# A change to a kernel

A Trainium2 kernel in raw Bass. Each change is traced through the code before it is run; then its result is given, and at the end why.

## The inputs

The reference program's inputs, by name, type and shape:

~~~text
L0_attn_x: float32 [1, 8192, 512]
L0_attn_W_in: float32 [512, 1536]
L0_attn_b_in: float32 [1536]
L0_attn_short_w: float32 [1536, 3]
L0_attn_short_b: float32 [1536]
L0_attn_W1: float32 [3, 64]
L0_attn_b1: float32 [64]
L0_attn_f1: float32 [64]
L0_attn_W2: float32 [64, 64]
L0_attn_b2: float32 [64]
L0_attn_f2: float32 [64]
L0_attn_W3: float32 [64, 512]
L0_attn_b3: float32 [512]
L0_attn_filter_bias: float32 [512]
L0_attn_W_out: float32 [512, 512]
L0_attn_b_out: float32 [512]
L0_ffn_controller: float32 [512, 32, 4]
L0_ffn_f1: float32 [512, 32, 4, 32]
L0_ffn_bias: float32 [32, 4, 32]
L0_ffn_f2: float32 [32, 4, 32, 512]
~~~

## The kernel

This version passes the check below. Parts that the changes do not touch are left out, as marked.

~~~python
from contextlib import ExitStack
import concourse.bass as bass
import numpy as np
from concourse import mybir
ALU = mybir.AluOpType
ACT = mybir.ActivationFunctionType
AX = mybir.AxisListType
F32 = mybir.dt.float32
F32R = mybir.dt.float32r
ds = bass.ds
P = 128
L = 8192
D = 512
DT = D // P
# ... lines 15 to 24 left out
ES = 128
EF = 32
GT = 32
G = L // GT
NT = L // P
Q = ES // 4
EPS = 1e-5
AHEAD = 3
ONE = 1
# ... lines 34 to 65 left out
def pipelined(eng, count, body):
    def step(j, off):
        def at(lag):
            s, use = (off + lag) % 2, j + (off + lag) // 2
            return (s, use) if not isinstance(j, int) or 0 <= 2 * use + s < count else None
        body(at)
    for n in range(-4, 2):
        step(n // 2, n % 2)
    with eng.Fori(1, count // 2 - 2) as j:
        step(j, 0)
        step(j, 1)
    for n in range(count - 4, count + 1):
        step(n // 2, n % 2)
def front_tables(ctx, nc):
    def sb(name, shape, dt=F32):
        return ctx.enter_context(nc.sbuf_tensor("f_" + name, shape, dt))
    return {"fwd": sb("fwd", [P, 2, P]), "fwd_h": sb("fwd_h", [P, 2, 2 * N2]),
            "fwd_x": sb("fwd_x", [P, 2, N2]), "inv": sb("inv", [P, 2, 2, P]),
            "w_a": sb("w_a", [P, D], F32R), "w_b": sb("w_b", [HID + 3, D], F32R),
            "ones": [sb(f"ones_{n}", [P, 3 * N2], F32R) for n in ("high", "low")]}
def output_tables(ctx, nc):
    def sb(name, shape, dt=F32):
        return ctx.enter_context(nc.sbuf_tensor("t_" + name, shape, dt))
    return {"wout": [sb(f"wout_{n}", [P, DT, D], F32R) for n in ("high", "low")], "ctrl": sb("ctrl", [P, DT, ES]),
            "ident": sb("ident", [P, P]), "grow": sb("grow", [P, DT, P]), "grow_c": sb("grow_c", [P, DT, N2]),
            "fbias": sb("fbias", [P, DT]), "bout": sb("bout", [P, D]), "eps": sb("eps", [P, 1]),
            "idft": [sb(f"idft{s}", [P, 2, P]) for s in range(AHEAD)],
            "x0": [sb(f"x0{s}", [P, DT, P]) for s in range(AHEAD)], "x": [sb(f"x{s}", [P, D]) for s in range(AHEAD)]}
def front_phase(nc, sem, A, S, K, F):
# ... lines 95 to 98 left out
    with ExitStack() as ctx:
        def sb(name, shape, dt=F32):
            return ctx.enter_context(nc.sbuf_tensor("p_" + name, shape, dt))
        def ps(name, shape):
            return ctx.enter_context(nc.psum_tensor("p_" + name, shape, F32))
        ident = sb("ident", [P, P])
        win_s = [sb(f"win_{n}", [P, DT, 3 * D], F32R) for n in ("high", "low")]
# ... lines 106 to 110 left out
        shared, top = K, W * HC + 2 * J * D
        keep = sb("keep", [P, W, 2, N1 + 1])
        halo = [sb("halo0", [P, W, 2, N1])[:], shared[:, 0:W * HC].rearrange("p (w a n) -> p w a n", w=W, a=2)]
        vt = [shared[:, W * HC + s * J * D:W * HC + (s + 1) * J * D].rearrange("p (j d) -> p j d", j=J) for s in range(2)]
# ... lines 115 to 119 left out
        sout = [K[:, top + s * D:top + (s + 1) * D] for s in range(2)] + [sb(f"sout{s}", [P, D])[:] for s in range(2, NS)]
# ... lines 121 to 128 left out
        pz = [ps(f"ps{s}", [P, D]) for s in range(2)]
# ... lines 130 to 138 left out
        u_ps, t_ok, halo_ok, chain = (sem(f"p_{n}") for n in ("u_ps", "t_ok", "halo_ok", "chain"))
        v_ok, v_turned, vt_ok, s_ps, sout_ok = (sem(f"p_{n}") for n in ("v_ok", "v_turned", "vt_ok", "s_ps", "sout_ok"))
        arg_ps, arg2_ps, red_ok, red2_ok, h1_ok, h2_ok, f_chain, f_turned, ht_ok, h_ps, hs_ok = (
            sem(f"p_{n}") for n in ("arg_ps", "arg2_ps", "red_ok", "red2_ok", "h1_ok", "h2_ok", "f_chain", "f_turned",
                                    "ht_ok", "h_ps", "hs_ok"))
# ... lines 144 to 148 left out
        NW, NK, NF = 1, 6, 12
# ... lines 150 to 155 left out
        def at(x):
# ... lines 157 to 159 left out
        def _(sp):
# ... lines 161 to 174 left out
            def load_dft(i):
                if i >= 2:
                    sp.wait_ge(h_ps, ONE + i - 1)
# ... lines 178 to 180 left out
            for x in range(W):
                sp.dma_start(win[x], wd[:, :, at(x)]).then_inc(w_in[x], 16)
# ... lines 183 to 188 left out
            sp.dma_start(ident[:], A["ident"]).then_inc(consts, 16)
# ... lines 190 to 204 left out
            def load_filter_out():
                sp.wait_ge(x_low, ONE + NCH - 1)
                w3 = A["W3"].rearrange("h (a c) -> h a c", a=2)
                b3 = A["b3"].rearrange("(o a c) -> o a c", o=1, a=2).to_broadcast([3, 2, HC])
# ... lines 209 to 256 left out
        def _(pool):
            for g in range(1, NCH + 1):
                c = wide(g)
                pool.wait_ge(x_high, ONE + g + 1)
                if g >= 2:
                    pool.wait_ge(u_ps, ONE + (g - 1) * W)
                split_low(pool, xT_s[g % 2][1][:, :, c], xT[:, :, c], xT_s[g % 2][0][:, :, c]).then_inc(x_low, 1)
        @block.tensor
        def _(pe):
            def unit(g, x):
# ... lines 267 to 286 left out
                o.then_inc(u_ps, 1)
            def turn_v(m):
                pe.wait_ge(v_ok, ONE + m + 1)
                pe.wait_ge(vt_ok, ONE + m)
                for j in range(J):
                    o = pe.transpose(pv[:, j, :], t[2][m % 2][:, j * P:(j + 1) * P], ident[:])
                o.then_inc(v_turned, 1)
            def stage(i, x):
# ... lines 295 to 306 left out
                if x == STAGES - 1:
                    o.then_inc(h_ps, 1)
# ... lines 309 to 316 left out
            def filter_turn(i):
                pe.wait_ge(h2_ok, ONE + i + 1)
                pe.wait_ge(ht_ok, ONE + i)
                for b in range(2):
                    o = pe.transpose(pf[:, 1, b * P:(b + 1) * P], h2[:, b * P:(b + 1) * P], ident[:])
# ... lines 322 to 325 left out
            pe.wait_ge(f_in, ONE + 16 * NF)
# ... lines 327 to 342 left out
        def _(act):
            def high(g):
                c = wide(g)
                act.wait_ge(x_in, ONE + (g + 1) * 16)
                if g >= 2:
                    act.wait_ge(u_ps, ONE + (g - 1) * W)
# ... lines 349 to 355 left out
            def tap(i, x):
# ... lines 357 to 359 left out
                act.wait_ge(u_ps, ONE + W + n + 1)
                if m >= 2:
                    if r == 0:
                        act.wait_ge(x0_st[m % 2], ONE + m // 2 * 16)
                    elif r == 1:
# ... lines 365 to 367 left out
                if i == NCH - 1:
                    nc.scalar.activation(t[r][m % 2][:, HC:CH].rearrange("p (a n) -> p a n", a=2), keep[:, w, :, 1:N1 + 1],
                                         ACT.Identity, bias=tbias[:, w:w + 1], scale=taps[:, w, 2:3])
                c = wide(i + 1)
                nc.scalar.activation(t[r][m % 2][:, c], pu[(W + n) % 3][:, c], ACT.Identity, bias=tbias[:, w:w + 1],
# ... lines 373 to 391 left out
            def high_w(x):
                act.wait_ge(w_in[x], ONE + 16)
                split_high(nc.scalar.copy, win_s[0][:, :, at(x)], win[x]).then_inc(w_high, 1)
# ... lines 395 to 397 left out
            for x in range(W):
# ... lines 399 to 402 left out
                act.wait_ge(u_ps, ONE + x + 1)
                keep_halo(0, x)
            act.wait_ge(ready, ONE + 2)
            for i in range(NCH + 1):
# ... lines 407 to 411 left out
                for x in range(W):
# ... lines 413 to 425 left out
                    elif i >= 2 and x == 0:
# ... lines 427 to 430 left out
        def _(dve):
# ... lines 432 to 435 left out
            for x in range(W):
                dve.wait_ge(w_high, ONE + x + 1)
                split_low(dve, win_s[1][:, :, at(x)], win[x], win_s[0][:, :, at(x)]).then_inc(w_low, 1)
            dve.wait_ge(consts, ONE + 16 * NK)
            step = Steps(dve, bias_step)
            step(dve.tensor_tensor(tsum[:], taps[:, :, 0], taps[:, :, 1], ALU.add))
            step(dve.tensor_tensor(tsum[:], tsum[:], taps[:, :, 2], ALU.add))
            step(dve.tensor_tensor(tbias[:], bin_[:], tsum[:], ALU.mult))
            dve.tensor_tensor(tbias[:], tbias[:], sbias[:], ALU.add).then_inc(ready, 1)
            step(dve.tensor_scalar(nbin[:], bin_[:], -1.0, None, ALU.mult))
            dve.wait_ge(bias_step, ONE + 4)
            dve.tensor_copy(keep[:, :, :, 0],
                            nbin[:].rearrange("p (w a) -> p w a", a=1).to_broadcast([P, W, 2])).then_inc(ready, 1)
            dve.wait_ge(ready, ONE + 2)
            dve.wait_ge(f_in, ONE + 16 * NF)
# ... lines 451 to 455 left out
            def angles(i, n):
# ... lines 457 to 460 left out
                elif i:
# ... lines 462 to 464 left out
                step = Steps(dve, f_chain, (2 * i + n) * 6)
                step(dve.tensor_scalar(arg[:], pf[:, 0, :], par[:, b:b + 1], par[:, f:f + 1], ALU.add, ALU.mult))
                step(dve.tensor_scalar(turns[:], arg[:], float(1 / (2 * np.pi)), magic, ALU.mult, ALU.add))
                step(dve.tensor_scalar(turns[:], turns[:], magic, None, ALU.subtract))
                for c in (c1, c2, c3):
                    step(dve.scalar_tensor_tensor(arg[:], turns[:], -c, arg[:], ALU.mult, ALU.add))
                dve.tensor_scalar(red[:], arg[:], pi, -pi, ALU.min, ALU.max).then_inc((red_ok, red2_ok)[n], 1)
            def taps_add(i, x):
# ... lines 473 to 475 left out
                T, U, B = t[r][m % 2], pu[(W + n) % 3], halo_of(i)
                base = m * PER + 4 * r
                def add(c, src, tap):
                    to = T[:, c].rearrange("p (a n) -> p a n", n=N1)
                    return dve.scalar_tensor_tensor(to, src.rearrange("p (a n) -> p a n", n=N1) if len(src.shape) == 2 else src,
                                                    taps[:, w, tap:tap + 1], to, ALU.mult, ALU.add)
                dve.wait_ge(t_ok, ONE + n + 1)
                known = 2 * N1 if i == NCH - 1 else 3 * N1
                if i == NCH - 1:
                    add(slice(3 * N1, CH), keep[:, w, 0:1, 1:N1 + 1], 1).then_inc(saved_ok, 1)
                add(slice(0, N1), B[:, w, 1:2, :], 1).then_inc(chain, 1)
                if i + 1 < NCH:
                    dve.wait_ge(halo_ok, ONE + W + n + 1)
                add(slice(N1, N1 + known), U[:, 0:known], 1).then_inc(chain, 1)
# ... lines 490 to 492 left out
                add(slice(HC, CH), U[:, 0:HC], 0).then_inc(chain, 1)
                add(slice(0, HC), B[:, w, :, :], 0).then_inc(chain, 1)
            def gate(m):
                i, k, q = m // DT, m % DT, m % 2
                dve.wait_ge(chain, ONE + m * PER + 12)
                dve.scalar_tensor_tensor(t[2][q][:], t[2][q][:], damp_c[:, k, i:i + 1], t[1][q][:], ALU.mult, ALU.mult
                                         ).then_inc(chain, 1)
                dve.wait_ge(chain, ONE + m * PER + 13)
                dve.tensor_tensor(t[2][q][:], t[2][q][:], damp[:, k, :], ALU.mult).then_inc(v_ok, 1)
            def keep_ht(i):
                dve.wait_ge(f_turned, ONE + i + 1)
                if i >= 2:
                    dve.wait_ge(h_ps, ONE + i - 1)
                dve.tensor_copy(ht[i % 2][:].rearrange("p b h j -> p (b h j)"), pf[:, 1, :]).then_inc(ht_ok, 1)
            def keep_hs(i):
                dve.wait_ge(h_ps, ONE + i + 1)
                if i >= 2:
                    dve.wait_ge(hs_st[i % 2], ONE + i // 2 * 32)
                dve.tensor_copy(hs[i % 2][:], p_h[:].rearrange("p (j a) h -> p j a h", a=1).to_broadcast(
# ... lines 512 to 535 left out
def frequency_phase(nc, sem, A, S, F, O):
    PAIRS = SLOTS // 2
    NA, NH, NV, NG, NY, NT2, NZ = 4, 3, 4, 3, 3, 2, 3
    B = N2
    LAG = 2
    with ExitStack() as ctx:
        def sb(name, shape, dt=F32):
            return ctx.enter_context(nc.sbuf_tensor("q_" + name, shape, dt))
# ... lines 544 to 546 left out
        wout = sb("wout", [P, DT, D])
        av = [sb(f"av{s}", [P, 2, D]) for s in range(NA)]
# ... lines 549 to 551 left out
        v = [sb(f"v{s}", [P, 2, D]) for s in range(NV)]
        y = [sb(f"y{s}", [P, 2, D]) for s in range(NY)]
        y2 = [sb(f"y2{s}", [P, 2, D]) for s in range(NT2)]
        z = [sb(f"z{s}", [P, 2, D]) for s in range(NZ)]
        pv = [ps(f"pv{s}", [P, D]) for s in range(2)]
        ph = ps("ph", [P, 3, 2, B])
        pg = [ps(f"pg{r}", [P, D]) for r in range(NG)]
        pz = [ps(f"pz{s}", [P, D]) for s in range(2)]
        carried, tiles_in, w_in, w_high, w_low = (sem(f"q_{n}") for n in ("carried", "tiles_in", "w_in", "w_high", "w_low"))
        v_ps, v_ok, h_ps, h_high, h_ok, g_ps, g_used, y_ok, z_ps, z_ok = (sem(f"q_{n}") for n in (
            "v_ps", "v_ok", "h_ps", "h_high", "h_ok", "g_ps", "g_used", "y_ok", "z_ps", "z_ok"))
# ... lines 563 to 580 left out
        def _(sp):
            def load(p):
                s = p % NA
                if p >= NA:
                    sp.wait_ge(v_ps, ONE + 2 * (p - NA) + 2)
                    sp.wait_ge(h_ps, ONE + p - NA + 1)
# ... lines 587 to 608 left out
            for p in range(-2, PAIRS + LAG):
# ... lines 610 to 622 left out
                if p == PAIRS // 4:
# ... lines 624 to 627 left out
                    sp.dma_start(O["bout"][:], A["b_out"].rearrange("(a d) -> a d", a=1).to_broadcast([P, D])
                                 ).then_inc(carried, 16)
                    sp.dma_start(O["ctrl"][:], A["ffn_controller"].rearrange("(k p) e -> p k e", p=P)).then_inc(carried, 16)
                    sp.dma_start(O["ident"][:], A["ident"]).then_inc(carried, 16)
# ... lines 632 to 636 left out
        def _(pe):
# ... lines 638 to 647 left out
            def spectra(p):
# ... lines 649 to 652 left out
                for a in range(2):
                    m = pe.matmul(ph[:, 0:2, a, :], ah[s][:, a, :], fwd_h[:, 1 if 2 * p + a else 0, :], start=True, stop=True)
                    if p == 0:
                        m = pe.matmul(ph[:, 2, a, :], ah[s][:, a, :], fwd_x[:, a, :], start=True, stop=True)
                m.then_inc(h_ps, 1)
# ... lines 658 to 689 left out
        def _(act):
# ... lines 691 to 695 left out
            def keep_h(p):
                act.wait_ge(h_ps, ONE + p + 1)
# ... lines 698 to 700 left out
                split_high(nc.scalar.copy, h_a[p % NH][:, 0:n, :], ph[:, 0:n].rearrange("p r a b -> p r (a b)")
# ... lines 702 to 721 left out
        def _(pool):
            nc.gpsimd.memset(O["eps"][:], EPS)
            for p in range(PAIRS):
# ... lines 725 to 728 left out
                for r in range(2):
                    pool.wait_ge(g_used, ONE + 4 * p + 3 + r)
                    pool.tensor_tensor(y[p % NY][:, r, :], y[p % NY][:, r, :], y2[p % NT2][:, r, :],
                                       (ALU.subtract, ALU.add)[r]).then_inc(y_ok, 1)
        @block.vector
        def _(dve):
            def low_h(p):
                s, n = p % NH, blocks(p)
                dve.wait_ge(h_high, ONE + p + 1)
                split_low(dve, h_b[s][0:HID, 0:n, :], ph[0:HID, 0:n].rearrange("p r a b -> p r (a b)"),
                          h_a[s][0:HID, 0:n, :]).then_inc(h_ok, 1)
            def multiply(p):
# ... lines 741 to 745 left out
                for r, half, dst, to in products(p):
                    k = tile(p, r)
                    dve.wait_ge(g_ps, ONE + k + 1)
                    into = (y[p % NY] if dst is y else y2[p % NT2])[:, to, :]
                    dve.tensor_tensor(into, pg[k % NG][:], v[p % NV][:, half, :], ALU.mult).then_inc(g_used, 1)
# ... lines 751 to 755 left out
def output_phase(nc, sem, A, S, K, O):
    TILES = N2
    HALF = TILES // 2
    UG = 16
    UNITS = N1 // UG
    NZ, NR = 3, 6
    with ExitStack() as ctx:
        def sb(name, shape):
            return ctx.enter_context(nc.sbuf_tensor("o_" + name, shape, F32))
        def ps(name, shape):
            return ctx.enter_context(nc.psum_tensor("o_" + name, shape, F32))
        ctrl, ident, grow, grow_c, fbias, bout, eps, wout_s = (O[n] for n in (
            "ctrl", "ident", "grow", "grow_c", "fbias", "bout", "eps", "wout"))
        zin = [sb(f"zin{s}", [P, 2, D]) for s in range(NZ)]
        idft, x0 = O["idft"], O["x0"]
        res = O["x"] + [sb(f"res{s}", [P, D]) for s in range(AHEAD, NR)]
# ... lines 772 to 783 left out
        po = [ps(f"po{s}", [P, D]) for s in range(2)]
# ... lines 785 to 787 left out
        x_in, x1_st = ([sem(f"o_{n}{s}") for s in range(NR)] for n in ("x_in", "x1_st"))
        (c_ps, c_used, gate_ok, offs_ok, y1_ok, y_ok, x_sum, o_ps, res_ok, stats_ok, var_ok, std_ok, inv_ok, norm_ok,
         out_ok, x_turned, xT_ok, l_ps, l_ok, top_ok) = (sem(f"o_{n}") for n in (
             "c_ps", "c_used", "gate_ok", "offs_ok", "y1_ok", "y_ok", "x_sum", "o_ps", "res_ok", "stats_ok", "var_ok",
# ... lines 792 to 803 left out
        def _(sp):
# ... lines 805 to 807 left out
            def load_z(n):
                s = n % NZ
                if n >= NZ:
                    sp.wait_ge(c_ps, ONE + n - NZ + 1)
# ... lines 812 to 821 left out
            def load_x(n):
                s = n % NR
                if n >= NR:
                    sp.wait_ge(x1_st[s], ONE + n // NR * 16)
                    sp.wait_ge(x_turned, ONE + n - NR + 1)
                sp.dma_start(res[s][:], xd[n]).then_inc(x_in[s], 16)
            def store_x1(n):
                sp.wait_ge(out_ok, ONE + n + 1)
                sp.dma_start(x1d[n], res[n % NR][:]).then_inc(x1_st[n % NR], 16)
# ... lines 831 to 840 left out
            for s in range(NR):
                sp.wait_ge(x1_st[s], ONE + 16 * len(range(s, TILES, NR)))
        @block.gpsimd
        def _(pool):
            for n in range(TILES):
# ... lines 846 to 849 left out
                pool.tensor_tensor(gate[n % 2][:], x0[n % NZ][:], grow_c[:, :, n:n + 1].to_broadcast([P, DT, P]),
                                   ALU.mult).then_inc(gate_ok, 1)
                if n >= AHEAD:
                    pool.wait_ge(x_in[n % NR], ONE + (n // NR + (n % NR >= AHEAD)) * 16)
                pool.tensor_tensor(res[n % NR][:], res[n % NR][:], bout[:], ALU.add).then_inc(x_sum, 1)
        @block.tensor
        def _(pe):
            def conv(n):
# ... lines 858 to 865 left out
                m.then_inc(c_ps, 1)
# ... lines 867 to 874 left out
            def turn(n):
                pe.wait_ge(out_ok, ONE + n + 1)
                pe.wait_ge(xT_ok, ONE + n)
                for k in range(DT):
                    m = pe.transpose(px[:, k, :], res[n % NR][:, k * P:(k + 1) * P], ident[:])
# ... lines 880 to 887 left out
            for n in STEPS:
# ... lines 889 to 894 left out
                if 0 <= n - 2 < TILES:
                    turn(n - 2)
        @block.scalar
        def _(act):
# ... lines 899 to 907 left out
            def root(n):
                act.wait_ge(var_ok, ONE + n + 1)
                nc.scalar.activation(std[n % 2][:], mv[n % 2][:, 1:2], ACT.Sqrt, bias=eps[:]).then_inc(std_ok, 1)
            def finish(n):
                act.wait_ge(norm_ok, ONE + n + 1)
                nc.scalar.activation(res[n % NR][:], res[n % NR][:], ACT.Identity, bias=mv[n % 2][:, 3:4],
# ... lines 914 to 938 left out
        def _(dve):
            def gated(n):
                s = n % 2
                dve.wait_ge(c_ps, ONE + n + 1)
# ... lines 943 to 945 left out
                dve.tensor_tensor(y[s][:], pc[s][:], grow[:], ALU.mult).then_inc(c_used, 1)
                dve.wait_ge(c_used, ONE + n + 1)
                dve.wait_ge(gate_ok, ONE + n + 1)
                dve.tensor_tensor(y[s][:], y[s][:], gate[s][:], ALU.mult).then_inc(y1_ok, 1)
                dve.wait_ge(y1_ok, ONE + n + 1)
                dve.wait_ge(offs_ok, ONE + n + 1)
                dve.tensor_tensor(y[s][:], y[s][:], offs[s][:], ALU.add).then_inc(y_ok, 1)
            def scale(n):
# ... lines 954 to 957 left out
                dve.tensor_scalar(x[:, 3:4], x[:, 0:1], x[:, 2:3], -1.0, ALU.mult, ALU.mult).then_inc(norm_ok, 1)
            def moments(n):
                r = res[n % NR]
                dve.wait_ge(o_ps, ONE + n + 1)
                dve.wait_ge(x_sum, ONE + n + 1)
                dve.tensor_tensor(r[:], po[n % 2][:], r[:], ALU.add).then_inc(res_ok, 1)
                dve.wait_ge(res_ok, ONE + n + 1)
                dve.bn_stats(stats[n % 2][:], r[:]).then_inc(stats_ok, 1)
                dve.wait_ge(stats_ok, ONE + n + 1)
                if n >= 2:
                    dve.wait_ge(out_ok, ONE + n - 1)
                dve.bn_aggr(mv[n % 2][:, 0:2], stats[n % 2][:]).then_inc(var_ok, 1)
            def low_y(n):
                dve.wait_ge(y_high, ONE + n + 1)
                if n >= 2:
                    dve.wait_ge(o_ps, ONE + n - 1)
                split_low(dve, y_s[n % 2][1][:], y[n % 2][:], y_s[n % 2][0][:]).then_inc(y_low, 1)
            def keep_logits(n):
                best, now = top[n // HALF], logit[:, :, n // HALF, n % HALF]
                dve.wait_ge(l_ps, ONE + n // 2 + 1)
                dve.tensor_scalar(now, pl[:, n % 2], float(tie[n % HALF]), None, ALU.add).then_inc(l_ok, 1)
                dve.wait_ge(l_ok, ONE + n + 1)
                if n % HALF:
                    dve.wait_ge(top_ok, ONE + n)
                    dve.tensor_tensor(best[:], best[:], now, ALU.max).then_inc(top_ok, 1)
                else:
                    dve.tensor_copy(best[:], now).then_inc(top_ok, 1)
            def choose(u):
                half, g = u // UNITS, u % UNITS * UG
                by_group = logit[:, g:g + UG, half, :]
                dve.wait_ge(top_ok, ONE + (half + 1) * HALF)
                dve.tensor_tensor(by_group, by_group,
                                  top[half][:, g:g + UG].rearrange("p (g a) -> p g a", a=1).to_broadcast([P, UG, GT]),
                                  ALU.is_equal)
            for n in STEPS:
                if 0 <= n + 1 < TILES:
                    gated(n + 1)
                if 0 <= n - 1 < TILES:
                    scale(n - 1)
                if 0 <= n + 1 < TILES:
                    low_y(n + 1)
                if 0 <= n < TILES:
                    moments(n)
                if 0 <= n - 3 < TILES and n % 2 == 0:
                    for a in range(2):
                        keep_logits(n - 4 + a)
                for u in chosen(n):
                    choose(u)
def experts_phase(nc, sem, A, S, K):
    GC = 64
    CHUNKS = G // GC
# ... lines 1009 to 1036 stand in the diff
        x_in = [sem(f"e_x_in{s}") for s in range(NX0)]
        ff_in = [sem(f"e_ff_in{s}") for s in range(NF)]
        u_ps, taken_ok = sem("e_u_ps"), [sem(f"e_taken_ok{s}") for s in range(2)]
        h_ps, hid_ok = sem("e_h_ps"), sem("e_hid_ok")
        res_in, res_st = ([sem(f"e_{n}{s}") for s in range(NR)] for n in ("res_in", "res_st"))
        late_in, late_st = ([sem(f"e_{n}{s}") for s in range(NL)] for n in ("late_in", "late_st"))
        c_ps, res_ok, stats_ok, var_ok, std_ok, inv_ok, norm_ok, out_ok = (sem(f"e_{n}") for n in (
            "c_ps", "res_ok", "stats_ok", "var_ok", "std_ok", "inv_ok", "norm_ok", "out_ok"))
        sem.start(nc)
        block = ctx.enter_context(nc.Block(no_gpsimd_drain=True))
# ... lines 1047 to 1063 stand in the diff
        number, taker, taken_by = {}, [], []
        for kind, c, i, on in numbered():
            number[kind, c, i] = len(taker)
            taken_by.append(1 + taker.count(on))
            taker.append(on)
        def x_slot(c, m):
            return m % (NX if c else NX0)
        def x_tile(c, m):
            return xt[m % NX][:] if c else first_xt[m % NX0]
        def x_uses(c, m):
            return (2 if c else 0) + (c - 1) * (TC // NX) * (c > 0) + m // (NX if c else NX0) + 1
        def res_of(m):
            return late[(m - LATE) % NL] if m >= LATE else res[m % NR][:]
        def stored_to(m):
            return late_st[(m - LATE) % NL] if m >= LATE else res_st[m % NR]
        @block.sync
        def _(sp):
            xr = S["X1"].rearrange("(n p) d -> n p d", p=P)
            def load_x(c, m):
                if c == 0 and m >= NX0:
                    sp.wait_ge(u_ps, ONE + number["send", 0, 2 * (m - NX0) + 1] + 1)
                elif c == 1 and m < NX:
                    sp.wait_ge(u_ps, ONE + number["send", 0, 2 * (m + NX0) + 1] + 1)
                elif c and m < NX:
                    sp.wait_ge(u_ps, ONE + number["send", c - 1, 2 * (m + TC - NX) + 1] + 1)
                elif c:
# ... lines 1090 to 1099 stand in the diff
                    if m >= LATE + NL:
                        sp.wait_ge(late_st[x], ONE + (m - LATE) // NL * 16)
                    elif x < NR:
                        for s in range(NR):
                            sp.wait_ge(res_st[s], ONE + 16 * len(range(s, LATE, NR)))
                    elif x < NR + NX:
                        sp.wait_ge(u_ps, ONE + number["send", CHUNKS - 1, 2 * TC - 1] + 1)
                    else:
                        sp.wait_ge(u_ps, ONE + number["quad", CHUNKS - 1, Q - 1] + 1)
                    sp.dma_start(res_of(m), xr[m]).then_inc(late_in[x], 16)
                else:
                    if m >= NR:
                        sp.wait_ge(res_st[m % NR], ONE + m // NR * 16)
                    sp.dma_start(res_of(m), xr[m]).then_inc(res_in[m % NR], 16)
            sp.dma_start(ident[:], A["ident"]).then_inc(consts, 16)
            sp.dma_start(side[:], A["side"]).then_inc(consts, 16)
            for m in range(2):
                load_x(0, m)
# ... lines 1118 to 1124 stand in the diff
                    if c == 0 and m + NX0 < TC:
                        load_x(0, m + NX0)
                    if c and m + NX < TC:
# ... lines 1128 to 1136 stand in the diff
                            for m in range(NX):
                                load_x(c + 1, m)
                            for m in range(NR):
                                load_res(c * TC + m)
                        else:
                            for m in range(NR + NX):
                                load_res(LATE + m)
            for m in range(NR + NX, TC):
                load_res(LATE + m)
            for s in range(NL):
                sp.wait_ge(late_st[s], ONE + 16 * TC // NL)
        @block.gpsimd
        def _(pool):
            nc.gpsimd.memset(eps[:], EPS).then_inc(eps_ok, 1)
        @block.tensor
        def _(pe):
            def bank_pair(u):
                if u >= NU:
                    pe.wait_ge(taken_ok[taker[u - NU]], ONE + taken_by[u - NU])
                return pun[u % NU]
            def all_taken(u):
                for on in (ON_ACT, ON_DVE):
                    pe.wait_ge(taken_ok[on], ONE + taker[:u + 1].count(on))
            def choices(c, b):
                to = bank_pair(number["pick", c, b])[:, 0]
                for m in range(PT):
                    t = (c * TC + b * PT + m) * P
                    x = pe.transpose(to[:, m * ES:(m + 1) * ES], K[:, t:t + P], ident[:])
                x.then_inc(u_ps, 1)
            def dispatch(c, m):
                b = m // PT
                u = number["pick", c, b]
                pe.wait_ge(x_in[x_slot(c, m)], ONE + x_uses(c, m) * 16)
                pe.wait_ge(taken_ok[taker[u]], ONE + taken_by[u])
                to = [bank_pair(number["send", c, 2 * m + h]) for h in range(2)]
                for k in range(DT):
# ... lines 1173 to 1197 stand in the diff
                    for h in range(2):
                        r = slice(h * 2 * EF, (h + 1) * 2 * EF)
                        x = pe.matmul(to[:, h, k * P:(k + 1) * P], ff[w][r, 1, k * P:(k + 1) * P], hid[s][r, :],
                                      start=True, stop=True)
                x.then_inc(u_ps, 1)
            def turn(c, n):
# ... lines 1204 to 1210 stand in the diff
                for b in range(2):
                    u = number["turn", c, 2 * m + b]
                    pe.wait_ge(taken_ok[taker[u]], ONE + taken_by[u])
                if j >= 2:
                    pe.wait_ge(res_ok, ONE + j - 1)
                for g in range(4):
                    r = slice(g * GT, (g + 1) * GT)
                    n = c * GP + 2 * m + g // 2
                    x = pe.matmul(pq[j % 2][r, :], K[:, j * P + g * GT:j * P + (g + 1) * GT], it[n % NI][:, g % 2, :],
                                  start=True, stop=True)
                x.then_inc(c_ps, 1)
            pe.wait_ge(consts, ONE + 48)
# ... lines 1223 to 1229 stand in the diff
                    if c and m < TC:
                        turn(c - 1, 2 * m)
# ... lines 1232 to 1238 stand in the diff
                    if c == CHUNKS and m:
                        combine(c - 1, m - 1)
# ... lines 1241 to 1251 stand in the diff
                return
# ... lines 1253 to 1266 stand in the diff
                    eng.wait_ge(c_ps, ONE + (j - NI) // 2 + 1)
                out, at = it[j % NI][:].rearrange("p g d -> p (g d)"), at.rearrange("p a x -> p (a x)")
            copy(out, at).then_inc(taken_ok[on], 1)
        @block.scalar
        def _(act):
            dst = S["out"].rearrange("a (n p) d -> (a n) p d", p=P)
            act.wait_ge(eps_ok, ONE + 1)
            def root(m):
                act.wait_ge(var_ok, ONE + m + 1)
                nc.scalar.activation(std[m % 2][:], mv[m % 2][:, 1:2], ACT.Sqrt, bias=eps[:]).then_inc(std_ok, 1)
            def finish(m):
                act.wait_ge(norm_ok, ONE + m + 1)
                nc.scalar.activation(res_of(m), res_of(m), ACT.Identity, bias=mv[m % 2][:, 3:4],
                                     scale=mv[m % 2][:, 2:3]).then_inc(out_ok, 1)
                act.wait_ge(out_ok, ONE + m + 1)
                act.dma_start(dst[m], res_of(m)).then_inc(stored_to(m), 16)
            def take(kind, c, n):
# ... lines 1284 to 1292 stand in the diff
                        take("turn", c - 1, 2 * m)
                    if c and m >= behind:
# ... lines 1295 to 1308 stand in the diff
        @block.vector
        def _(dve):
# ... lines 1311 to 1326 stand in the diff
                if m >= LATE:
                    dve.wait_ge(late_in[(m - LATE) % NL], ONE + ((m - LATE) // NL + 1) * 16)
                else:
                    dve.wait_ge(res_in[m % NR], ONE + (m // NR + 1) * 16)
                dve.tensor_tensor(res_of(m), pq[m % 2][:], res_of(m), ALU.add).then_inc(res_ok, 1)
            def moments(m):
                dve.wait_ge(res_ok, ONE + m + 1)
                dve.bn_stats(stats[m % 2][:], res_of(m)).then_inc(stats_ok, 1)
                dve.wait_ge(stats_ok, ONE + m + 1)
                if m >= 2:
                    dve.wait_ge(out_ok, ONE + m - 1)
                dve.bn_aggr(mv[m % 2][:, 0:2], stats[m % 2][:]).then_inc(var_ok, 1)
            def scale(m):
                x = mv[m % 2]
                dve.wait_ge(std_ok, ONE + m + 1)
                dve.reciprocal(x[:, 2:3], std[m % 2][:]).then_inc(inv_ok, 1)
                dve.wait_ge(inv_ok, ONE + m + 1)
                dve.tensor_scalar(x[:, 3:4], x[:, 0:1], x[:, 2:3], -1.0, ALU.mult, ALU.mult).then_inc(norm_ok, 1)
            def take(kind, c, n):
                keep(dve, dve.tensor_copy, ON_DVE, kind, c, n)
            clear(0)
            dve.wait_ge(consts, ONE + 48)
# ... lines 1349 to 1369 stand in the diff
                            clear(c)
# ... lines 1371 to 1381 stand in the diff
            phase(nc, Semaphores(ctx, nc), A, S, *tables)
    with nc.sbuf_tensor("k_shared", [P, L], F32) as K:
        with ExitStack() as made:
            F = front_tables(made, nc)
            run(front_phase, K, F)
            O = output_tables(made, nc)
            run(frequency_phase, F, O)
            run(output_phase, K, O)
        run(experts_phase, K)
def constants():
    f = np.float32
    c = {"ident": np.eye(P), "side": np.eye(2)[np.arange(P) // GT % 2]}
    t = (np.arange(L, dtype=f) / f(L - 1)).astype(f)
    ang = (f(2.0 * np.pi) * np.arange(L, dtype=f) / f(L)).astype(f)
    phase = (f(0.0001) * ang).astype(f)
    pos = np.stack([t, np.cos(phase), -np.sin(phase)])[:, ::-1].reshape(3, N1, N2).transpose(0, 2, 1)
    c["pos"] = pos.reshape(3, NCH, 2, CH // 2).transpose(2, 0, 1, 3).reshape(6, NCH, CH // 2)
    delta = np.abs(np.linspace(np.log(0.01) / 0.3, np.log(0.01) / 1.5, D)).astype(f).astype(np.float64)
    dk = delta.reshape(DT, P).T[:, :, None]
    J = CH // N1
    c["damp"] = np.exp(-dk * (np.arange(J)[:, None] + N2 * np.arange(N1)).reshape(-1) / (L - 1))
    c["damp_c"] = np.exp(-dk * np.arange(NCH) * J / (L - 1))
    c["grow"] = np.exp(-dk * (1 - N2 * np.arange(N1) / (L - 1)))
    c["grow_c"] = np.exp(dk * np.arange(N2) / (L - 1))
    n1, n2, k1 = np.arange(N1)[:, None, None], np.arange(N2)[None, :, None], np.arange(SLOTS)[None, None, :]
    th = 2 * np.pi * ((N2 * n1 + n2) * k1 % N) / N
    alt = np.where(np.arange(N1) % 2, -1.0, 1.0)
    re, im = np.cos(th), -np.sin(th)
    im[:, :, 0] = alt[:, None]
    c["dft1"] = np.stack([re, im], axis=2)
    back = np.stack([2 * np.cos(th), -2 * np.sin(th)], axis=0) / 256
    back[0, :, :, 0] = 1 / 256
    back[1, :, :, 0] = alt[:, None] / 256
    c["idft2"] = back.transpose(3, 2, 0, 1)
    a = np.arange(N2)
    w = 2 * np.pi * (np.outer(a, a) % N2) / N2
    C, Sn = np.cos(w), np.sin(w)
    fwd = np.block([[C, -Sn], [Sn, C]])
    inv = np.block([[C, Sn], [-Sn, C]]) / N2
    fwd0 = np.zeros((P, P))
    inv0 = np.zeros((P, P))
    fwd0[:N2, 0] = 1
    fwd0[:N2, N2] = np.where(a % 2, -1.0, 1.0)
    inv0[0, :N2] = 1
    inv0[N2, :N2] = np.where(a % 2, -1.0, 1.0)
    for p in range(1, 32):
        v = 2 * np.pi * a * p / N2
        fwd0[:N2, p], fwd0[:N2, N2 + p] = np.cos(v), -np.sin(v)
# ... lines 1430 to 1449 left out
SCRATCH = {"X0": (D, L),
           "SV": (SLOTS, SPITCH, D), "SH": (SLOTS, 2 * N2, 2 * HID), "ONES": (3, SLOTS // 2, 3, 2, N2), "Z": (N2, ZPITCH, D), "X1": (L, D)}
def laid_out(inputs):
# ... lines 1453 to 1457 left out
    x = a["L0_attn_x"][0].reshape(N1, N2, D)
    a["L0_attn_xT"] = np.concatenate([x[:, -2:], x[:, :-2]], axis=1).transpose(2, 1, 0).reshape(D, L)
    a["L0_ffn_controller"] = a["L0_ffn_controller"].reshape(D, 4, Q).transpose(0, 2, 1).reshape(D, ES)
    f1 = a.pop("L0_ffn_f1").reshape(DT, P, 4, Q, EF).transpose(1, 3, 0, 2, 4).reshape(P, Q, 1, D)
    a["L0_ffn_bias"] = a["L0_ffn_bias"].reshape(4, Q, EF).transpose(0, 2, 1).reshape(P, Q)
    f2 = a.pop("L0_ffn_f2").reshape(4, Q, EF, D).transpose(0, 2, 1, 3).reshape(P, Q, 1, D)
    a["L0_ffn_f"] = np.concatenate([f1, f2], axis=2)
    return {name: np.ascontiguousarray(v) for name, v in a.items()}
def build(nc, arrays, debug=()):
    A, S = {}, {}
# ... lines 1468 to 1472 left out
        S[name] = nc.dram_tensor("s_" + name, shape, F32, kind=kind).ap()
    S["out"] = nc.dram_tensor("out_0", (1, L, D), F32, kind="ExternalOutput").ap()
# ... lines 1475 to 1484 left out
~~~

## The check

Each version is built for the chip and then run in the instruction-level simulator with its race detector on. The run must end, and the outputs must be finite and agree with the reference within bounds. A version can fail by a data race, a semaphore race, a deadlock, NaN or inf, wrong values, a read of memory that it has not written, or a refusal by the build. The simulator fills memory that was never written with NaN and refuses most reads of bytes that still belong to an earlier tile.

## Change 1, to the kernel above

~~~diff
--- before.py
+++ after.py
@@ -1009,28 +1009,29 @@
     TC = GC * GT // P
     PT = TC // 4
     GP = GC // 2
-    NU, NF, NX, NI, NR, NL, NX0 = 3, 4, 2, 3, 3, 8, 8
+    NU, NO, NF, NX, NI, NR, NL, NX0 = 3, 4, 8, 2, 3, 3, 8, 8
     LATE = (CHUNKS - 1) * TC
     ON_ACT, ON_DVE = 0, 1
     with ExitStack() as ctx:
         def sb(name, shape, dt=F32):
             return ctx.enter_context(nc.sbuf_tensor("e_" + name, shape, dt))
         taken = sb("taken", [P, DT * GC * ES])
-        rows = taken[:].rearrange("p (k n e) -> p k n e", k=DT, e=ES)
+        rows = taken[:].rearrange("p (k b e g) -> p k b e g", k=DT, b=GP, e=ES)
         ident, side, eps = sb("ident", [P, P]), sb("side", [P, 2]), sb("eps", [P, 1])
-        bias, nbias, back = sb("bias", [P, Q]), sb("nbias", [P, Q]), sb("back", [P, Q, 2])
-        ff = [sb(f"ff{s}", [P, 2, D]) for s in range(NF)]
+        bias, nbias, back = sb("bias", [P, Q]), sb("nbias", [P, Q]), sb("back", [P, Q, 4])
+        own = [sb(f"ff{s}", [P, 2, D]) for s in range(NO)]
         xt = [sb(f"xt{s}", [P, D]) for s in range(NX)]
         it = [sb(f"it{s}", [P, 2, D]) for s in range(NI)]
-        picked = [sb(f"picked{b}", [P, PT, ES]) for b in range(3)]
-        hid = [sb(f"hid{s}", [P, GC * 2]) for s in range(2)]
+        picked = sb("picked", [P, 2, PT * ES])
+        ff = own + [picked] + it
+        hid = [sb(f"hid{s}", [P, GP * 4]) for s in range(4)]
         res = [sb(f"res{s}", [P, D]) for s in range(NR)]
         stats = [sb(f"stats{s}", [P, 6]) for s in range(2)]
         mv = [sb(f"mv{s}", [P, 4]) for s in range(2)]
         std = [sb(f"std{s}", [P, 1]) for s in range(2)]
         pun = [ctx.enter_context(nc.psum_tensor(f"e_pun{s}", [P, 2, D], F32)) for s in range(NU)]
         pq = [ctx.enter_context(nc.psum_tensor(f"e_pq{s}", [P, D], F32)) for s in range(2)]
-        ph = [p[:, 0:GC * 2] for p in pq]
+        ph = [pq[s // 2][:, s % 2 * GP * 4:(s % 2 + 1) * GP * 4] for s in range(4)]
         first_xt = [x[:] for x in xt] + [i[:, h, :] for i in it for h in range(2)]
         late = [r[:] for r in res] + [x[:] for x in xt] + [ff[0][:, 0, :], ff[0][:, 1, :], ff[1][:, 0, :]]
         consts, eps_ok, zero_ok, prep, back_ok = (sem(f"e_{n}") for n in ("consts", "eps_ok", "zero_ok", "prep", "back_ok"))
@@ -1047,17 +1048,16 @@
         def numbered():
             for c in range(CHUNKS + 1):
                 if c < CHUNKS:
-                    yield "pick", c, 0, ON_ACT
-                    yield "pick", c, 1, ON_ACT
+                    yield "pick", c, 0, ON_DVE
                 for m in range(TC + 1):
                     if c and m < TC:
                         yield "turn", c - 1, 2 * m, ON_ACT
-                        yield "turn", c - 1, 2 * m + 1, ON_DVE if c < CHUNKS or m % 2 else ON_ACT
+                        yield "turn", c - 1, 2 * m + 1, ON_ACT
                     if c < CHUNKS and m:
-                        yield "send", c, 2 * m - 2, ON_ACT
-                        yield "send", c, 2 * m - 1, ON_ACT if c and m % 2 else ON_DVE
-                        if m in (PT, 2 * PT):
-                            yield "pick", c, m // PT + 1, ON_ACT
+                        yield "send", c, 2 * m - 2, ON_DVE
+                        yield "send", c, 2 * m - 1, ON_ACT
+                        if m % PT == 1 and m < 3 * PT:
+                            yield "pick", c, m // PT + 1, ON_DVE
                 if c < CHUNKS:
                     for i in range(Q):
                         yield "quad", c, i, (ON_ACT, ON_DVE)[i % 2]
@@ -1090,10 +1090,17 @@
                     sp.wait_ge(u_ps, ONE + number["send", c, 2 * (m - NX) + 1] + 1)
                 sp.dma_start(x_tile(c, m), xr[c * TC + m]).then_inc(x_in[x_slot(c, m)], 16)
             def load_weights(n):
-                if n >= NF:
+                c, x = n // Q, n % NF
+                if n % Q < NF and x == NO:
+                    sp.wait_ge(u_ps, ONE + number["send", c, 2 * TC - 1] + 1)
+                elif n % Q < NF and x > NO and c == 0:
+                    sp.wait_ge(u_ps, ONE + number["send", 0, 2 * TC - 1] + 1)
+                elif n % Q < NF and x > NO:
+                    sp.wait_ge(c_ps, ONE + c * TC)
+                elif n >= NF:
                     b = n - NF
                     sp.wait_ge(u_ps, ONE + number["quad", b // Q, b % Q] + 1)
-                sp.dma_start(ff[n % NF][:], A["ffn_f"][:, n % Q]).then_inc(ff_in[n % NF], 16)
+                sp.dma_start(ff[x][:], A["ffn_f"][:, n % Q]).then_inc(ff_in[x], 16)
             def load_res(m):
                 if m >= LATE:
                     x = (m - LATE) % NL
@@ -1118,7 +1125,7 @@
             sp.dma_start(bias[:], A["ffn_bias"]).then_inc(consts, 16)
             for m in range(2, NX0):
                 load_x(0, m)
-            for n in range(NF):
+            for n in range(NO):
                 load_weights(n)
             for c in range(CHUNKS):
                 for m in range(TC):
@@ -1128,9 +1135,11 @@
                         load_x(c, m + NX)
                     if c and NX - 1 <= m < TC - NR + NX - 1:
                         load_res((c - 1) * TC + m + NR - NX + 1)
+                for i in range(NO, NF):
+                    load_weights(c * Q + i)
                 for i in range(Q):
                     n = c * Q + i
-                    if n + NF < CHUNKS * Q:
+                    if i + NF < Q or i + NF < Q + NO and c + 1 < CHUNKS:
                         load_weights(n + NF)
                     if i == Q // 2:
                         if c + 1 < CHUNKS:
@@ -1173,25 +1182,25 @@
                     for g in range(4):
                         r = slice(g * GT, (g + 1) * GT)
                         w = pe.matmul(to[g // 2][:, g % 2, k * P:(k + 1) * P], x_tile(c, m)[r, k * P:(k + 1) * P],
-                                      picked[(4 * c + b) % 3][r, m % PT, :], start=True, stop=True)
+                                      picked[r, b % 2, m % PT * ES:(m % PT + 1) * ES], start=True, stop=True)
                         if k == DT - 1 and g % 2:
                             w.then_inc(u_ps, 1)
             def layer1(c, i):
                 n = c * Q + i
-                s, w = n % 2, n % NF
+                s, w = n % 4, n % NF
                 pe.wait_ge(ff_in[w], ONE + (n // NF + 1) * 16)
-                if i >= 2:
-                    pe.wait_ge(hid_ok, ONE + n - 1)
-                to = ph[s].rearrange("p (n a) -> p n a", a=2)
+                if i >= 4:
+                    pe.wait_ge(hid_ok, ONE + n // 2 * 2 - 2)
+                to = ph[s].rearrange("p (b a g) -> p b a g", a=2, g=2)
                 for k in range(DT):
                     for e in range(4):
                         r = slice(e * EF, (e + 1) * EF)
-                        x = pe.matmul(to[r, :, e % 2], ff[w][:, 0, k * P + e * EF:k * P + (e + 1) * EF],
-                                      rows[:, k, :, 4 * i + e], start=(k == 0), stop=(k == DT - 1))
+                        x = pe.matmul(to[r, :, e % 2, :], ff[w][:, 0, k * P + e * EF:k * P + (e + 1) * EF],
+                                      rows[:, k, :, 4 * i + e, :], start=(k == 0), stop=(k == DT - 1))
                 x.then_inc(h_ps, 1)
             def layer2(c, i):
                 n = c * Q + i
-                s, w = n % 2, n % NF
+                s, w = n % 4, n % NF
                 to = bank_pair(number["quad", c, i])
                 pe.wait_ge(hid_ok, ONE + n + 1)
                 for k in range(DT):
@@ -1204,7 +1213,7 @@
                 to = bank_pair(number["turn", c, n])
                 for g in range(2):
                     for k in range(DT):
-                        x = pe.transpose(to[:, g, k * P:(k + 1) * P], rows[:, k, 2 * n + g, :], ident[:])
+                        x = pe.transpose(to[:, g, k * P:(k + 1) * P], rows[:, k, n, :, g], ident[:])
                 x.then_inc(u_ps, 1)
             def combine(c, m):
                 j = c * TC + m
@@ -1223,7 +1232,6 @@
             for c in range(CHUNKS + 1):
                 if c < CHUNKS:
                     choices(c, 0)
-                    choices(c, 1)
                 if c:
                     all_taken(number["quad", c - 1, Q - 1])
                 for m in range(TC + 1):
@@ -1232,7 +1240,7 @@
                         turn(c - 1, 2 * m + 1)
                     if c < CHUNKS and m:
                         dispatch(c, m - 1)
-                        if m in (PT, 2 * PT):
+                        if m % PT == 1 and m < 3 * PT:
                             choices(c, m // PT + 1)
                     if c and c < CHUNKS and m < TC:
                         combine(c - 1, m)
@@ -1241,11 +1249,13 @@
                 if c < CHUNKS:
                     all_taken(number["send", c, 2 * TC - 1])
                     pe.wait_ge(zero_ok, ONE + c + 1)
-                    layer1(c, 0)
-                    for i in range(Q):
-                        if i + 1 < Q:
-                            layer1(c, i + 1)
-                        layer2(c, i)
+                    for i in range(-2, Q, 2):
+                        for a in range(2):
+                            if i + 2 < Q:
+                                layer1(c, i + 2 + a)
+                        for a in range(2):
+                            if i >= 0:
+                                layer2(c, i + a)
         def keep(eng, copy, on, kind, c, n):
             u = number[kind, c, n]
             if taker[u] != on:
@@ -1253,14 +1263,13 @@
             eng.wait_ge(u_ps, ONE + u + 1)
             at = pun[u % NU][:]
             if kind == "pick":
-                out, at = picked[(4 * c + n) % 3][:].rearrange("p m e -> p (m e)"), at[:, 0]
+                out, at = picked[:, n % 2], at[:, 0]
             elif kind == "send":
                 m, half = n // 2, n % 2
-                out = rows[:, :, 4 * m + 2 * half:4 * m + 2 * half + 2].rearrange("p k g e -> p g k e")
-                at = at.rearrange("p g (k e) -> p g k e", k=DT)
+                out, at = rows[:, :, 2 * m + half], at.rearrange("p g (k e) -> p k e g", k=DT)
             elif kind == "quad":
-                out = rows[:, :, :, 4 * n:4 * n + 4].rearrange("p k n (h a) -> p (k n) h a", h=2)
-                at = at.rearrange("p h (n a) -> p n h a", a=2)
+                out = rows[:, :, :, 4 * n:4 * n + 4, :].rearrange("p k b (h a) g -> p (k b) h (a g)", h=2)
+                at = at.rearrange("p h (b x) -> p b h x", x=4)
             else:
                 j = c * GP + n
                 if j >= NI:
@@ -1284,9 +1293,6 @@
                 keep(act, nc.scalar.copy, ON_ACT, kind, c, n)
             for c in range(CHUNKS + 1):
                 behind = 1 if c < CHUNKS else 2
-                if c < CHUNKS:
-                    take("pick", c, 0)
-                    take("pick", c, 1)
                 for m in range(TC + behind):
                     j = (c - 1) * TC + m - behind
                     if c and m < TC:
@@ -1295,14 +1301,10 @@
                         root(j)
                     if c and m < TC:
                         take("turn", c - 1, 2 * m + 1)
-                    if c < CHUNKS and m:
-                        take("send", c, 2 * m - 2)
                     if c and m >= behind:
                         finish(j)
                     if c < CHUNKS and m:
                         take("send", c, 2 * m - 1)
-                        if m in (PT, 2 * PT):
-                            take("pick", c, m // PT + 1)
                 if c < CHUNKS:
                     for i in range(Q):
                         take("quad", c, i)
@@ -1311,16 +1313,16 @@
             def clear(c):
                 if c:
                     dve.wait_ge(res_ok, ONE + c * TC)
-                for p in ph:
-                    x = dve.memset(p, 0.0)
+                for p in pq:
+                    x = dve.memset(p[:, 0:2 * GP * 4], 0.0)
                 x.then_inc(zero_ok, 1)
             def hidden(c, i):
                 n = c * Q + i
                 dve.wait_ge(h_ps, ONE + n + 1)
-                if i >= 2:
-                    dve.wait_ge(u_ps, ONE + number["quad", c, i - 2] + 1)
-                dve.scalar_tensor_tensor(hid[n % 2][:].rearrange("p (n a) -> p n a", a=2), ph[n % 2].rearrange("p (n a) -> p n a", a=2),
-                                         nbias[:, i:i + 1], back[:, i:i + 1, :].to_broadcast([P, GC, 2]), ALU.max, ALU.add
+                if i >= 4:
+                    dve.wait_ge(u_ps, ONE + number["quad", c, i - 4] + 1)
+                dve.scalar_tensor_tensor(hid[n % 4][:].rearrange("p (b x) -> p b x", x=4), ph[n % 4].rearrange("p (b x) -> p b x", x=4),
+                                         nbias[:, i:i + 1], back[:, i:i + 1, :].to_broadcast([P, GP, 4]), ALU.max, ALU.add
                                          ).then_inc(hid_ok, 1)
             def add(m):
                 dve.wait_ge(c_ps, ONE + m + 1)
@@ -1349,21 +1351,23 @@
             step = Steps(dve, prep)
             step(dve.tensor_scalar(nbias[:], bias[:], 0.0, None, ALU.min))
             step(dve.tensor_scalar(bias[:], bias[:], 0.0, None, ALU.max))
-            for x in range(2):
-                step(dve.scalar_tensor_tensor(back[:, :, x], bias[:], side[:, x:x + 1], nbias[:], ALU.mult, ALU.add))
+            for x in range(4):
+                step(dve.scalar_tensor_tensor(back[:, :, x], bias[:], side[:, x // 2:x // 2 + 1], nbias[:], ALU.mult, ALU.add))
             step(dve.tensor_tensor(bias[:], bias[:], nbias[:], ALU.add))
             dve.tensor_scalar(nbias[:], bias[:], -1.0, None, ALU.mult).then_inc(back_ok, 1)
             dve.wait_ge(back_ok, ONE + 1)
             for c in range(CHUNKS + 1):
                 behind = 1 if c < CHUNKS else 2
+                if c < CHUNKS:
+                    take("pick", c, 0)
                 for m in range(TC + behind):
                     j = (c - 1) * TC + m - behind
-                    if c and m < TC:
-                        take("turn", c - 1, 2 * m + 1)
                     if c and m >= behind:
                         scale(j)
                     if c < CHUNKS and m:
-                        take("send", c, 2 * m - 1)
+                        take("send", c, 2 * m - 2)
+                        if m % PT == 1 and m < 3 * PT:
+                            take("pick", c, m // PT + 1)
                     if c and behind - 1 <= m < TC + behind - 1:
                         add(j + 1)
                         if c < CHUNKS and m == TC - 1:
@@ -1371,11 +1375,13 @@
                         moments(j + 1)
                 if c == CHUNKS:
                     break
-                hidden(c, 0)
-                for i in range(Q):
-                    if i + 1 < Q:
-                        hidden(c, i + 1)
-                    take("quad", c, i)
+                for i in range(-2, Q, 2):
+                    for a in range(2):
+                        if i + 2 < Q:
+                            hidden(c, i + 2 + a)
+                    for a in range(2):
+                        if i >= 0:
+                            take("quad", c, i + a)
 def program(nc, A, S):
     def run(phase, *tables):
         with ExitStack() as ctx:
~~~

### Trace

**1. Hunks in order.**
- Constants: NF goes 4→8 and NO=4 is new. `ff = own + [picked] + it`. `rows` becomes k,b,e,g. `back` gets 4 columns, `hid` 4 slots, and `ph` 4 views over two `pq` banks.
- `numbered`: picks go to DVE, turns to ACT, sends are split. Picks 1, 2, 3 come at m=1, 5, 9.
- `load_weights` and the SP loop: new waits for slots 4..7, and loads of slots 4..7 after the m loop.
- `dispatch`: reads `picked[r, b % 2, ...]`.
- `layer1`/`layer2`: slots n%4, and the `hid_ok` wait rounded to pairs.
- `turn`, `choices`, PE loop: new `rows` view, new pick points, quads in pairs.
- `keep`, ACT loop: new views, and takes removed from ACT.
- `clear`, `hidden`, DVE prep and DVE loop: 256 columns cleared per `pq`, hidden in pairs, takes moved.

**2. Sizes.** TC=16, PT=4, GP=32, CHUNKS=4, Q=32. `picked` shrinks from 6 KiB to 4 KiB, `hid` grows from 1 KiB to 2 KiB, and `back` adds 256 bytes. The net is a reduction, so space is no issue. `picked` is [P,2,512], the shape of an `ff` slot.

**3. Do the layouts agree?** `taken` holds 4·32·128·2 = 32768 elements per partition, as before. Send writes `rows[:, :, 2 * m + half]` as k,e,g, and the source `p g (k e) -> p k e g` matches. For a quad, `layer2` puts hid column b·4+a·2+g at k·128 plus that. The take reads `p h (b x)` with 128 blocks of 4, and the target merges (k b) at step 256 and (a g) at unit step. They agree. `back` column x uses `side[:, x // 2]`, and x//2 is a, so the unused half gives max(0,-b)+min(b,0)=0.

**4. Does the taker order match the numbers?** At trip m, PE issues turn 2m, turn 2m+1, send 2m-2, send 2m-1, possibly a pick, then combine. ACT takes turn 2m, turn 2m+1, send 2m-1. DVE takes send 2m-2, then the pick. Each is ascending in u, so `taken_by` is consistent. With three bank pairs, a trip numbered u0..u0+4 has its pick waiting on u0+1 (ACT). The next turns wait on u0+2 (DVE, before `add`) and u0+3 (ACT, after `finish(j)`). `finish` needs `scale` of the same trip, which needs `root`, and `root` sits after only turn 2m. No cycle appears.

**5. `picked` halves.** Pick 2 is transposed at m=5 after dispatch(4), and overwrites half 0, last read by dispatch(3). Pick 3 at m=9 follows dispatch(8) and overwrites half 1, last read by dispatch(7). The DVE copy waits `u_ps` for the pick, and MATMULs complete in program order, so the earlier reads are over. Dispatch waits `taken_ok[taker[u]]` before reading.

**6. `picked` and `it` as weight slots.** For n=c·32+4, SP waits for send 2·TC-1, the last reader of `picked`. For slots 5..7 at c=0 the same wait covers `first_xt` tiles. At c≥1, `sp.wait_ge(c_ps, ONE + c * TC)` covers combine up to j=16c-1, the last reader of `it`. In the other direction, pick 0 and the first turn of the next chunk wait a `u_ps` count later than quad 31, so their overwrites follow the weight reads.

**7. Weight counts.** Initial loads are n=0..3. After each m loop come i=4..7. Trips i=0..23 load 8..31, and i=24..27 load 0..3 of the next chunk, each waiting on quad n-8. Each slot thus gets its loads in ascending n, and `ONE + (n // NF + 1) * 16` matches. The `late` list uses only `own` slots 0 and 1 and waits for the last quad.

**8. Are the `hid` slots safe?** `hidden(i)` waits quad i-4 for i≥4, matching four slots. At the chunk edge the earlier quads were all taken. This closes.

**9. Two `ph` views per bank: accumulation.** `pq` is [P, 512] fp32, exactly one 2 KiB bank. `ph[0]` is columns 0..127 of `pq[0]`, `ph[1]` columns 128..255 of the same bank, and `ph[2]`, `ph[3]` share `pq[1]`. A `start=True` clears the bank's bits in its quadrant, not the data. `layer1(c, 0)` finishes k=0..3 before `layer1(c, 1)` starts, and the four e groups lie in different quadrants. No open sum is broken.

**10. Two `ph` views per bank: simultaneous access.** The Trainium skill's PSUM page says a TensorE write and a VectorE read in one bank × quadrant at once is a collision even at disjoint columns. Is PE kept out of the bank while DVE reads?
- PE at i=-2 runs `layer1(c, 0)`, whose last matmul does `.then_inc(h_ps, 1)`. It then goes straight to `layer1(c, 1)`. With i<4 the only wait there is `ff_in[1]`, loaded long before.
- DVE runs `hidden(c, 0)`: `dve.wait_ge(h_ps, ONE + n + 1)` with n=0 passes at ONE+1, when only layer1(0) has completed. It reads `ph[0]` in `pq[0]`, all 128 partitions.
- Meanwhile layer1(1) issues 16 matmuls into `ph[1]`, again `pq[0]`, all four quadrants.

**11. Does another line order them?** In the steady state, n=4 and n=5 both wait `hid_ok` at ONE + n//2·2-2 = ONE+2, so hidden(0) and hidden(1) have left bank 0 before either write. That closes reading of the old pair against writing of the new. It leaves hidden(4), admitted at `h_ps` ONE+5, beside layer1(5), whose `hid_ok` need was already met. At the last pair, hidden(30) needs ONE+31 in chunk 0 while layer1(31) is next on PE. hidden(4) also waits for quad 0, which may delay it, but orders nothing against layer1(5). `zero_ok` and `all_taken` both precede layer1(0). The unprinted trips hold nothing between the two printed `layer1` calls in `for a in range(2)`. The version before had `ph` in separate banks, so this conflict is new.

**12. Remaining places.** `clear(c)` waits `res_ok` at c·TC before its memsets, and PE waits `zero_ok` before layer1. The next chunk's `combine` into `pq` follows layer2(31), which waited the final `hid_ok`. Both close.

**13. Weighing.** Indexing, counts and slot reuse hold. The one fault is hidden(2k) reading a bank that layer1(2k+1) writes, with no semaphore between them. It is met first at chunk 0, pair 0, where DVE can start as soon as the first group completes while PE continues. The bytes are disjoint, so values would probably stay right in a model without collisions. The expected failure is the PSUM bank conflict reported as a race.

Verdict before the run: it fails with a data race (chance of passing: 12 in 100).

### Result

The version failed with a data race.

~~~text
PsumBankConflict: PSUM bank conflict (core 0): DVE READ(e_pq0) and the earlier PE WRITE(e_pq0) both use PSUM bank 6, partitions 0-31, and nothing orders them: the earlier instruction is PE instruction #5889 and engine DVE is only synchronized with PE instructions through #5876.
Prior Instruction I-20319 :  PE Matmult out=[dt.float32@e_pq0_set+128:[[512, 32], [4, 32], [1, 2]]] in=[dt.float32@e_taken_set+24584:[[32768, 128], [256, 32], [1, 2]], dt.float32@e_ff1_set+384:[[1024, 128], [1, 32]]] start_tensor_calc=False stop_tensor_calc=True tile_size=(128, 32) tile_position=(0, 0) 
Current Instruction I-27578 : DVE TensorScalarPtr wait:S[e_h_ps]>=2 out=[dt.float32@e_hid0_set:[[128, 128], [1, 128]]] in=[dt.float32@e_pq0_set:[[512, 128], [1, 128]], dt.float32@e_nbias_set:[[32, 128], [1, 1]], dt.float32@e_back_set:[[128, 128], [0, 32], [1, 4]]] op0=AluOpType.max reverse0=False op1=AluOpType.add reverse1=False apply_transpose=False is_tensor_scalar_addr=False is_scalar_tensor_tensor=True is_tensor_tensor_scan=False negate_second_output=False  update:S[e_hid_ok]++1
~~~

## Trying a fix

Steps 10 and 11 found this: `e_h_ps>=2` is hidden(0) reading `ph[0]`. The write at `e_pq0` column 128 from `e_ff1` is layer1(1), instruction #5889, thirteen past #5876. The read must wait for its pair's second layer1.

~~~diff
--- before.py
+++ after.py
@@ -1319,5 +1319,5 @@
             def hidden(c, i):
                 n = c * Q + i
-                dve.wait_ge(h_ps, ONE + n + 1)
+                dve.wait_ge(h_ps, ONE + n // 2 * 2 + 2)
                 if i >= 4:
                     dve.wait_ge(u_ps, ONE + number["quad", c, i - 4] + 1)
~~~

Both reads of a pair now follow both of its layer1 groups, and the rounded `hid_ok` wait already keeps the next `layer1` writes to that bank within the chunk behind both reads. The new wait cannot close a cycle: layer1(i+3) precedes layer2(i) on PE and needs only earlier hiddens. The main risk is a later fault that this early stop hid, in chunk edges or in the shared `picked` and `it` slots, though their waits trace as closed. Chance of passing: 83 in 100.

The patched version passed the check.

The run confirms that the pair-rounded wait ends the conflict and that no second fault lay behind it in the simulator; the patched version was not run on a chip. The patch cures the fault. The words "needs only earlier hiddens" above leave out the wait of `layer1` on `ff_in`; the passing run shows that it closes no cycle either. The patch gives up only the overlap of `hidden(2k)` with `layer1(2k+1)`, which was itself the fault. Odd slots keep their old count, and the printed code shows no other place to mend.

## Why change 1 failed

The Trainium skill's PSUM page gives the deciding rule: two engines may not touch one bank × quadrant at once, disjoint columns included. It measured error 1004 and mostly wrong data for the colliding reader, so an overlap would harm a chip run too (not run here). Before the change, `ph = [p[:, 0:GC * 2] for p in pq]` gave each slot its own bank, and `pe.wait_ge(hid_ok, ONE + n - 1)` guarded its reuse.

The trace in hindsight. Steps 10 and 11 decided it, and what they say of the missing order holds: the `hid_ok` wait protects only old pairs from new ones. The side remark in step 11 that the wait for quad 0 may delay `hidden(4)` does not hold: `layer2(c, 0)` comes before `layer1(c, 4)` on PE, and DVE takes quad 1 before `hidden(c, 4)`, so that count is already reached. Step 11's remark on unprinted trips needed no left-out line: both `layer1` calls stand in the diff.

To carry over. When a change packs two PSUM accumulators that had separate banks into one bank, check that each ScalarE or VectorE access to that bank is ordered, one way or the other, against every access by another engine to the same bank and quadrant, not only against the matmul group that produced its columns.
